# A change to a kernel

A Trainium2 kernel in raw Bass. Each change is traced through the code before it is run; then its result is given, and at the end why.

## The inputs

From the reference program:

~~~python
kernel_name = 'mk_conv_seq_d1_conv_nhwc192_r2_188ace'
~~~

The reference program's inputs, by name, type and shape:

~~~text
x: float32 [8, 64, 64, 96]
L0_conv_u_w: float32 [288, 96]
L0_conv_u_b: float32 [288]
L0_conv_v_w: float32 [288, 96]
L0_conv_v_b: float32 [288]
L0_conv_o_w: float32 [96, 288]
L0_conv_o_b: float32 [96]
L0_conv_rpe1_pos_w: float32 [256, 1]
L0_conv_rpe1_pos_b: float32 [256]
L0_conv_rpe1_lw: float32 [3, 256, 256]
L0_conv_rpe1_lb: float32 [3, 256]
L0_conv_rpe1_out_w: float32 [288, 256]
L0_conv_rpe1_out_b: float32 [288]
L0_conv_rpe2_pos_w: float32 [256, 1]
L0_conv_rpe2_pos_b: float32 [256]
L0_conv_rpe2_lw: float32 [3, 256, 256]
L0_conv_rpe2_lb: float32 [3, 256]
L0_conv_rpe2_out_w: float32 [288, 256]
L0_conv_rpe2_out_b: float32 [288]
~~~

## The kernel

This version passes the check below. Parts that the changes do not touch are left out, as marked.

~~~python
import itertools
import concourse.bass as bass
from concourse import mybir
from contextlib import ExitStack
IMAGES, HEIGHT, WIDTH, E = 8, 64, 64, 96
D = 288
RPE, LAYERS = 256, 3
EPS = 1e-8
P = 128
H = P // 2
NB = 4
STEPS = HEIGHT // 2
HALVES = IMAGES // NB
ALL_STEPS = HALVES * STEPS
KE = E + 1
NCH = 3
KW = (P, P, D - 2 * P)
REST = 3 * KW[2]
UNIT = 8
UNITS = D // UNIT
RC = RPE // P
TOK = NB * P
CH = 4
CHUNKS = STEPS // CH
PAIRS = 4
STAGES = 3
EARLY = 256
ROOT_GUESS = 0x1FBD1DF5
def tno_kernel(nc, x, x_eT, u_wT, u_b, v_wT, v_b, o_wT, o_b, pos_w, pos_b, lwT, lb, out_wT, out_b, out):
    f32, f32r, i32 = mybir.dt.float32, mybir.dt.float32r, mybir.dt.int32
    ALU, ACT, AX = mybir.AluOpType, mybir.ActivationFunctionType, mybir.AxisListType
    ctx = ExitStack()
    with ctx:
        base = -(-nc.sbuf_base // 32) * 32
        def place(name, shape, offset, dtype=f32):
            return nc.alloc_sbuf_tensor_at(name, shape, dtype, offset=base + offset)
        V_BYTES = STEPS * D * NB * 4
        v = place("v", [P, D // 2, STEPS * NB, 2], 0)
        free_rows = place("free_rows", [P, D // 2, 2, P], 0)
        def rows(first, count, width=P, partitions=slice(0, P)):
            return free_rows[partitions, first:first + count, 1, 0:width]
        CHUNK_ROWS = CH * NB
        FREE_CHUNKS = CHUNKS // 2
        LW = FREE_CHUNKS * CHUNK_ROWS
        OW = LW + 2 * LAYERS * RC * RC
        OB = OW + 2 * RC * NCH
        RH = OB + 2 * NCH
        RSQ, RIN, W_RAW = RH + 2 * RC, RH + 4 * RC, RH + 6 * RC
        X_FREE = W_RAW + 2 * NCH
        assert X_FREE + CHUNK_ROWS <= D // 2
        def lw_row(n, o, layer, c):
            return LW + ((n * RC + o) * LAYERS + layer) * RC + c
        def by_network(first):
            return rows(first, 2 * RC).rearrange("p (n c) k -> p n c k", n=2)
        r_h, r_sq, r_in = by_network(RH), by_network(RSQ), by_network(RIN)
        V = V_BYTES
        U_BYTES = D * NB * 4
# ... lines 58 to 60 left out
        XHL = [22528, 32768]
        xh = [place(f"xh{k}", [KE, TOK], V + XHL[k], f32r) for k in range(2)]
        xl = [place(f"xl{k}", [KE, TOK], V + XHL[k] + 2048, f32r) for k in range(2)]
# ... lines 64 to 68 left out
        def x_chunk(c):
            if c < FREE_CHUNKS:
                return rows(CHUNK_ROWS * c, CHUNK_ROWS, E)
            if c == FREE_CHUNKS:
# ... lines 73 to 79 stand in the diff
        x_sq = place("x_sq", [P, CH * NB, E], V + 43008)
        r_a = place("r_a", [P, 2, D], V + 50688)
        r_diag = place("r_diag", [P, 2, P], V + 52992)
        r_pos = place("r_pos", [P, P], V + 54016)
        r_ones = place("r_ones", [P, P], V + 54528)
        r_posi = place("r_posi", [P, P], V + 55040, i32)
        wo_raw = place("wo_raw", [P, NCH, E], V + 20608)
        r_pw = place("r_pw", [P, 2, 2, RC], V + 20480)
        r_lb = place("r_lb", [P, 2, LAYERS, RC], V + 20512)
        K = V + 55552
        wv = place("wv", [KE, 2, D], K, f32r)
        wu = place("wu", [KE, 2, D], K + 2304, f32r)
        wo = place("wo", [P, 5, E], K + 4608, f32r)
        minus = place("minus", [P, 1], K + 6528)
        ident = place("ident", [P, P], K + 6560)
        swap = place("swap", [P, P], K + 7072)
        rn = place("rn", [P, ALL_STEPS * NB], K + 7584)
        n_tmp = place("n_tmp", [P, 3, CH * NB + 2], K + 8608)
        assert base + K + 8832 <= nc.sbuf_usable_end
        def u_tile(half, r):
            return u_out if half or r % 2 else u_in[:, 2]
        ps = ctx.enter_context(nc.psum_tensor("ps", [P, 8, 512], f32))
# ... lines 102 to 107 stand in the diff
            return ctx.enter_context(nc.semaphore(name))
        x_first_loaded, x_all_loaded = sem("x_first_loaded"), sem("x_all_loaded")
        weights_loaded, wo_loaded, wo_split = sem("weights_loaded"), sem("wo_loaded"), sem("wo_split")
        w_split, w_lows = sem("w_split"), sem("w_lows")
        pos_loaded, rpe_loaded = sem("pos_loaded"), sem("rpe_loaded")
        zeroed, consts_ready, positions = sem("zeroed"), sem("consts_ready"), sem("positions")
        dve_chain, norm_chain = sem("dve_chain"), sem("norm_chain")
        rpe_squared, rpe_summed, rpe_diag = sem("rpe_squared"), sem("rpe_summed"), sem("rpe_diag")
        rpe_spread, rpe_normed, rpe_layer = sem("rpe_spread"), sem("rpe_normed"), sem("rpe_layer")
        a_ready, a_stored = sem("a_ready"), sem("a_stored")
        xn_loaded, squared, norms_summed, norms_ready = (
            sem("xn_loaded"), sem("squared"), sem("norms_summed"), sem("norms_ready"))
        xa_loaded = [sem(f"xa_loaded{k}") for k in range(2)]
        x_scaled, x_transposed, xh_ready, xl_ready = (
            sem("x_scaled"), sem("x_transposed"), sem("xh_ready"), sem("xl_ready"))
        projected, silu_done = sem("projected"), sem("silu_done")
        rows_set, g_rows_set = sem("rows_set"), sem("g_rows_set")
        ua_stored = [sem(f"ua_stored{k}") for k in range(2)]
        ub_stored = sem("ub_stored")
        u_loaded = [sem(f"u_loaded{k}") for k in range(CH)]
        ug_part, ug_ready, y_transposed = sem("ug_part"), sem("ug_ready"), sem("y_transposed")
        gh_ready, gl_ready = sem("gh_ready"), sem("gl_ready")
        o_projected, o_ready = sem("o_projected"), sem("o_ready")
        xe_loaded = [[sem(f"xe_loaded{h}{k}") for k in range((2, CH)[h])] for h in range(2)]
        o_stored = [[sem(f"o_stored{h}{k}") for k in range((2, CH)[h])] for h in range(2)]
        stage_loaded = [sem(f"stage_loaded{k}") for k in range(STAGES)]
# ... lines 134 to 141 stand in the diff
        def wait(engine, semaphore, count):
            if isinstance(count, int) and count <= 0:
                return
            engine.wait_ge(semaphore, count)
        def chunks(engine, body, alone=1, after=None, tail=2):
            for c in range(alone):
                body(c, c == 0, False)
            if after:
                after()
            with engine.Fori(alone, CHUNKS - tail) as c:
                body(c, False, False)
            for c in range(CHUNKS - tail, CHUNKS):
# ... lines 154 to 160 stand in the diff
            def rows_of(half, step, steps, i):
                j, first = step // (STEPS // 2), STEPS * half + 2 * (step % (STEPS // 2))
                return x[first:first + 2 * steps].rearrange("s (q c) (j i e) -> j i c (s q) e", q=2, j=2, i=2)[j, i]
            def tokens_of(array, half, step):
                j, first = step // (STEPS // 2), STEPS * half + 2 * (step % (STEPS // 2))
                return array[first:first + 2].rearrange("s e (j m) -> j e s m", j=2)[j]
            def load_x_all(c):
# ... lines 168 to 179 stand in the diff
                                 ).then_inc(weights_loaded, 16)
            load_x_all(1)
            sp.dma_start(r_lb[:], lb).then_inc(rpe_loaded, 16)
# ... lines 183 to 203 left out
            def load_norms(j):
                sp.wait_ge(norms_summed, 1 + CHUNKS + j)
                for i in range(2):
                    sp.dma_start(x_n[H * i:H * i + H], rows_of(1, CH * j, CH, i)).then_inc(xn_loaded, 16)
# ... lines 208 to 210 left out
            def load_u(half, t, r):
                sp.dma_start(u_in[:, r % CH].rearrange("p n c -> p (n c)"),
                             u_dram[half, bass.ds(t, 1)].rearrange("s p m -> p (s m)")).then_inc(u_loaded[r % CH], 16)
# ... lines 214 to 226 left out
            def load_stage(half, n):
                k = n % STAGES
                if n >= STAGES:
                    sp.wait_ge(toepA_ready, UNITS * half + n - STAGES + 1)
                    sp.wait_ge(toepB_ready, 2 * (UNITS * half + n - STAGES + 1))
# ... lines 232 to 238 stand in the diff
                    load_x_all(c + 3)
# ... lines 240 to 246 stand in the diff
                    if 0 <= part < A_PARTS:
                        store_a(part)
# ... lines 249 to 279 stand in the diff
            def phase_b0():
                sp.wait_ge(x_transposed, STEPS + 1)
# ... lines 282 to 329 left out
        def _(pool):
# ... lines 331 to 336 left out
            for k in range(2):
                nc.gpsimd.tensor_copy(swap[:, H * k:H * k + H], ident[:, H - H * k:P - H * k]).then_inc(consts_ready, 1)
            nc.gpsimd.iota(r_posi[:], pattern=[[-1, P]], base=WIDTH - 1, channel_multiplier=0).then_inc(positions, 1)
            pool.wait_ge(positions, 1)
            nc.gpsimd.tensor_copy(r_pos[:], r_posi[:]).then_inc(positions, 1)
            def scale(xs, source, r):
# ... lines 343 to 349 stand in the diff
                pool.wait_ge(norms_ready, CHUNKS + chunk + 2)
                pool.wait_ge(xa_loaded[r % 2], 32 * loads)
                scale(STEPS + t, xa[r % 2][:], r)
# ... lines 353 to 377 stand in the diff
            for c in range(CHUNKS):
                phase_a(c, c == 0, c == CHUNKS - 1)
            def zero(tile, count):
                for k in range(2):
                    nc.gpsimd.memset(tile[H * k:H * k + H, :, H - H * k:P - H * k], 0.0).then_inc(toep_zeroed, 1)
# ... lines 383 to 423 left out
        def _(act):
            def high_x(xs, r, bank=X_BANK):
                act.wait_ge(x_transposed, xs + 1)
                wait(act, projected, PAIRS * (xs - 1))
                nc.scalar.copy(xh[r % 2][0:E], ps[0:E, bank]).then_inc(xh_ready, 1)
# ... lines 429 to 444 stand in the diff
                if k < 2:
                    nc.scalar.copy(tile[:, 2 * k], ps[:, bank]).then_inc(gh_ready, 1)
                else:
                    w = KW[2]
                    nc.scalar.copy(tile[0:w, 4], ps[0:w, bank]).then_inc(gh_ready, 1)
                    nc.scalar.copy(tile[2 * w:3 * w, 4], ps[0:w, bank]).then_inc(gh_ready, 1)
            act.wait_ge(weights_loaded, 4 * 16)
            for n, w in enumerate((wv, wu)):
                nc.scalar.copy(w[:, 0].rearrange("p (h q) -> p h q", h=NCH), rows(W_RAW + NCH * n, NCH, E, slice(0, KE))
                               ).then_inc(w_split, 1)
            high_x(0, 0)
# ... lines 456 to 471 stand in the diff
                    act.wait_ge(vt_transposed, N + 1)
                    wait(act, conv_done, N - 1)
                    nc.scalar.copy(vt[n % 2][:], ps[:, VT_BANK:VT_BANK + 2].rearrange("p b (c m) -> p (b c) m", m=P)
                                   ).then_inc(vt_ready, 1)
                def evacuate_y(n):
                    act.wait_ge(conv_done, UNITS * half + n + 1)
# ... lines 478 to 484 stand in the diff
                                       ).then_inc(conv_out, 1)
                evacuate_vt(0)
                for n in range(UNITS):
# ... lines 488 to 524 left out
        def _(dve):
            links = [0]
            def link(instruction):
                links[0] += 1
                instruction.then_inc(dve_chain, 1)
                dve.wait_ge(dve_chain, links[0])
# ... lines 531 to 544 left out
            def norms(first_step, steps, batch, layer=None):
                cols = steps * NB
                wide = cols if layer is None else cols + 2
                total, root, inv = (n_tmp[:, k, 0:wide] for k in range(3))
                small = [lambda: nc.vector.tensor_scalar(total[:, 0:cols], total[:, 0:cols], 1.0 / E, None, ALU.mult)]
                small += inverse(total, root, inv)
                small += [lambda: nc.vector.reciprocal(rn[:, bass.ds(first_step * NB, cols)], root[:, 0:cols])]
                links = len(small) - 1
                def piece(k):
                    if k == 0:
# ... lines 555 to 561 stand in the diff
                    if k == links and layer is not None:
                        link(nc.vector.reciprocal(inv[:, cols:wide], root[:, cols:wide]))
                        for n in range(2):
                            nc.vector.tensor_scalar(r_diag[:, n], ident[:], inv[:, cols + n:cols + n + 1], None,
                                                    ALU.mult).then_inc(rpe_diag, 1)
                return [lambda k=k: piece(k) for k in range(len(small))]
            def sum_squares(steps, x2, batch, squares):
# ... lines 569 to 577 stand in the diff
                return norms(STEPS + CH * j, CH, 1 + CHUNKS + j)
            def run(pieces):
                for piece in pieces:
                    piece()
            def rpe_square():
                nc.vector.tensor_tensor(out=rows(RSQ, 2 * RC), in0=rows(RH, 2 * RC), in1=rows(RH, 2 * RC), op=ALU.mult
                                        ).then_inc(rpe_squared, 1)
            def rpe_norm(layer):
# ... lines 586 to 633 stand in the diff
                for c in range(RC):
# ... lines 635 to 660 stand in the diff
                nc.vector.tensor_copy(wo[:, 0:4:2], wo_raw[:, 0:2]).then_inc(wo_split, 1)
                nc.vector.tensor_copy(wo[0:REST + 2, 4], wo_raw[0:REST + 2, 2]).then_inc(wo_split, 1)
                nc.vector.tensor_scalar(minus[bias], ident[bias, REST + 1:REST + 2], -1.0, None, ALU.mult
# ... lines 664 to 669 left out
                nc.vector.scalar_tensor_tensor(out=wo[bias, 4], in0=wo[bias, 4].bitcast(f32), scalar=minus[bias],
                                               in1=wo_raw[bias, 2], op0=ALU.mult, op1=ALU.add).then_inc(wo_split, 1)
            split_wo()
            def phase_c(half):
                def toeplitz(axis, n):
                    N = UNITS * half + n
# ... lines 676 to 689 stand in the diff
                    add_x(0, STEPS - 1, STEPS - 1, 16 * (STEPS // 2))
                dve.wait_ge(projected, PAIRS * STEPS * (half + 1))
# ... lines 692 to 695 left out
                else:
                    dve.wait_ge(ua_stored[1], 16 * (STEPS // 2))
                toeplitz(1, 1)
                for n in range(UNITS):
# ... lines 700 to 718 stand in the diff
                dve.wait_ge(gh_ready, (NCH + 1) * m + (k + 1 if k < 2 else k + 2))
# ... lines 720 to 724 left out
            def add_x(half, t, r, loads):
# ... lines 726 to 729 left out
                bank = O_BANK if half == 0 else 6 + r % 2
# ... lines 731 to 758 left out
            chunks(dve, body1)
            for t in range(STEPS - 2, STEPS):
# ... lines 761 to 798 stand in the diff
                wait(pe, xl_ready, xs)
# ... lines 800 to 817 stand in the diff
                    last = nc.tensor.transpose(columns[:, n // 2, n % 2], u_in[:, r % CH, n, k * P:k * P + KW[k]], ident[:])
                last.then_inc(y_transposed, 1)
            def project_out(m, tile, bank, free, which=range(NCH)):
                for k in which:
# ... lines 822 to 824 left out
                    if k < NCH - 1:
                        for s, (gp, wp) in enumerate(SPLIT):
                            nc.tensor.matmul(ps[0:E, bank], wo[:, 2 * k + wp], tile[:, 2 * k + gp],
                                             start=(k + s == 0), stop=False)
# ... lines 829 to 860 stand in the diff
                    wait(pe, vt_ready, N)
                    for c in range(UNIT):
                        last = nc.tensor.transpose(ps[:, VT_BANK + c // NB, (c % NB) * P:(c % NB + 1) * P],
                                                   v[:, UNIT // 2 * n + c // 2, :, c % 2], (ident, swap)[c // NB][:])
                    last.then_inc(vt_transposed, 1)
                def along_columns(n):
# ... lines 867 to 870 left out
                    for c in range(NB):
                        for i, o, b in ((0, 0, 0), (1, 1, 0), (0, 1, 1), (1, 0, 1)):
                            of, to, ch = slice(H * i, H * i + H), slice(H * o, H * o + H), NB * b + c
# ... lines 874 to 900 left out
            def body0(c, first, last):
                for r in range(CH):
                    t = CH * c + r
                    xs = STEPS + t
                    start = first and r == 0
                    banks = [Y_BANK + (NCH * r + k) % 2 for k in range(NCH)]
                    if start:
# ... lines 908 to 914 stand in the diff
                        transpose_g(0, t, r, k, banks[k], 0 if start else NCH * t + (k - 1))
                    if not start:
# ... lines 917 to 940 stand in the diff
                        project_out(STEPS + t - 1, g1[(r + 1) % 2], 6 + (r + 1) % 2, 0 if first and r < 3 else STEPS + t - 2)
# ... lines 942 to 976 left out
~~~

## The check

Each version is built for the chip and then run in the instruction-level simulator with its race detector on. The run must end, and the outputs must be finite and agree with the reference within bounds. A version can fail by a data race, a semaphore race, a deadlock, NaN or inf, wrong values, a read of memory that it has not written, or a refusal by the build. The simulator fills memory that was never written with NaN and refuses most reads of bytes that still belong to an earlier tile.

## Change 1, to the kernel above

~~~diff
--- before.py
+++ after.py
@@ -73,7 +73,9 @@
                 return free_rows[:, X_FREE:X_FREE + CHUNK_ROWS, 1, P - E:P]
             return x_late[c - FREE_CHUNKS - 1][:]
         x_n = place("x_n", [P, CH * NB, E], V + 22528)
-        stage = [place(f"stage{k}", [P, 2, H, UNIT], V + U_BYTES * k) for k in range(STAGES)]
+        stage_place = [place(f"stage{k}", [P, 2, H, UNIT], V + U_BYTES * k) for k in range(CH)]
+        STAGE_PLACES = ((0, 1, 3), (0, 1, 2))
+        stage = [[stage_place[k] for k in places] for places in STAGE_PLACES]
         toepA = [place(f"toepA{k}", [P, UNIT, H], V + (50688, 52736)[k]) for k in range(2)]
         toepB = [place(f"toepB{k}", [P, UNIT, P], V + (32768, 28672)[k]) for k in range(2)]
         vt = [place(f"vt{k}", [P, UNIT, P], V + (36864, 45056)[k]) for k in range(2)]
@@ -102,6 +104,9 @@
         X_BANK, O_BANK, Y_BANK = 6, 7, 4
         VT_BANK = 4
         SET_BANK = [0, 2]
+        A_SETS, R_BANK = 3, 7
+        def pair_banks(half, t, pair):
+            return 2 * ((PAIRS * t + pair) % A_SETS if half == 0 else pair % 2)
         u_dram = nc.dram_tensor("u_dram", (HALVES, STEPS, P, D * NB), f32, kind="Internal").ap()
         a_dram = nc.dram_tensor("a_dram", (2, UNITS, P, UNIT), f32, kind="Internal").ap()
         def sem(name):
@@ -134,8 +139,11 @@
         toepA_ready, toepB_ready = sem("toepA_ready"), sem("toepB_ready")
         vt_transposed, vt_ready = sem("vt_transposed"), sem("vt_ready")
         toep_zeroed = sem("toep_zeroed")
-        columns_done, conv_done, conv_out = sem("columns_done"), sem("conv_done"), sem("conv_out")
-        WARM = 30
+        columns_done, conv_done = sem("columns_done"), sem("conv_done")
+        conv_out, conv_crossed = sem("conv_out"), sem("conv_crossed")
+        FIRST = 2
+        HIGH_FROM = LAYERS + 2
+        WARM = (12, 34, 8)
         A_UNITS = 4
         A_PARTS = UNITS // A_UNITS
         RPE_LOADS = 1 + 2 * (RC + RC + 1)
@@ -154,7 +162,12 @@
                 body(c, False, c == CHUNKS - 1)
         Y_PARTS, TILES = 3, 4
         def conv_through(engine, half, unit):
-            engine.wait_ge(conv_out, Y_PARTS * (UNITS * half + unit + 1))
+            before = half * (Y_PARTS * (UNITS - 1) + 1)
+            if unit < UNITS - 1:
+                engine.wait_ge(conv_out, before + Y_PARTS * (unit + 1))
+            else:
+                engine.wait_ge(conv_out, before + Y_PARTS * unit + 1)
+                engine.wait_ge(conv_crossed, 2 * (half + 1))
         block = ctx.enter_context(nc.Block())
         @block.sync
         def _(sp):
@@ -168,12 +181,12 @@
                 wait(sp, x_all_loaded, 32 * c)
                 for i in range(2):
                     sp.dma_start(x_chunk(c)[H * i:H * i + H], rows_of(0, CH * c, CH, i)).then_inc(x_all_loaded, 16)
-            for first, steps, loaded in ((0, 1, x_first_loaded), (1, CH - 1, x_all_loaded)):
+            sp.dma_start(r_pw[:, 0], pos_w).then_inc(pos_loaded, 16)
+            sp.dma_start(r_pw[:, 1], pos_b).then_inc(pos_loaded, 16)
+            for first, steps, loaded in ((0, FIRST, x_first_loaded), (FIRST, CH - FIRST, x_all_loaded)):
                 for i in range(2):
                     sp.dma_start(x_chunk(0)[H * i:H * i + H, NB * first:NB * (first + steps)],
                                  rows_of(0, first, steps, i)).then_inc(loaded, 16)
-            sp.dma_start(r_pw[:, 0], pos_w).then_inc(pos_loaded, 16)
-            sp.dma_start(r_pw[:, 1], pos_b).then_inc(pos_loaded, 16)
             for n, (weight, bias) in enumerate(((v_wT, v_b), (u_wT, u_b))):
                 for array, partitions in ((weight, slice(0, E)), (bias, slice(E, KE))):
                     sp.dma_start(rows(W_RAW + NCH * n, NCH, E, partitions), array.rearrange("p (h q) -> p h q", h=NCH)
@@ -232,7 +245,7 @@
                 src = a_dram[0, n]
                 runs = bass.AP(src.tensor, src.offset, [[UNIT, H], [UNITS * P * UNIT, 2], [1, H * UNIT]])
                 for i in range(2):
-                    sp.dma_start(stage[k][H * i:H * i + H].rearrange("p a k c -> p a (k c)"), runs
+                    sp.dma_start(stage[half][k][H * i:H * i + H].rearrange("p a k c -> p a (k c)"), runs
                                  ).then_inc(stage_loaded[k], 16)
             def phase_a(c, first, last):
                 if c + 3 < CHUNKS:
@@ -240,7 +253,7 @@
                 for r in range(CH):
                     if last and r == 1:
                         sp.wait_ge(a_stored, 32 * A_PARTS)
-                        for n in range(2):
+                        for n in range(STAGES):
                             load_stage(0, n)
                     store_u(0, CH * c + r, u_tile(0, r), ua_stored[r % 2])
                     part = CH * (c - LAYERS - 1) + r
@@ -249,31 +262,27 @@
             for c in range(CHUNKS):
                 phase_a(c, c == 0, c == CHUNKS - 1)
             def phase_c(half):
-                if half == 0:
-                    sp.wait_ge(ua_stored[0], 16 * (STEPS // 2))
-                    load_stage(0, 2)
-                    sp.wait_ge(ua_stored[1], 16 * (STEPS // 2))
-                    load_norms(0)
                 for n in range(STAGES, UNITS):
                     load_stage(half, n)
-                    if half == 0 and n % 4 == 2 and 0 < n // 4 < CHUNKS:
+                    if half == 0 and n == STAGES + 1:
+                        for k in range(2):
+                            sp.wait_ge(ua_stored[k], 16 * (STEPS // 2))
+                        load_u(0, 2, 2)
+                        load_norms(0)
+                    if half == 0 and n % 4 == 3 and 0 < n // 4 < CHUNKS:
                         load_norms(n // 4)
                 if half == 0:
                     sp.wait_ge(norms_summed, 1 + 2 * CHUNKS)
                     load_xa(0, 0)
                     load_xa(1, 1)
+                else:
+                    sp.wait_ge(ub_stored, 16 * STEPS)
+                    load_u(1, 3, 3)
                 for k in range(STAGES):
                     n = UNITS - STAGES + k
                     sp.wait_ge(toepA_ready, UNITS * half + n + 1)
                     sp.wait_ge(toepB_ready, 2 * (UNITS * half + n + 1))
-                    if k == 0:
-                        if half:
-                            sp.wait_ge(ub_stored, 16 * STEPS)
-                        else:
-                            sp.wait_ge(ua_stored[1], 16 * (STEPS // 2))
-                    load_u(half, k, k)
-                sp.wait_ge(columns_done, TILES * (UNITS * half + UNITS - 1))
-                load_u(half, 3, 3)
+                    load_u(half, STAGE_PLACES[half][k], STAGE_PLACES[half][k])
                 sp.wait_ge(columns_done, TILES * (UNITS * half + UNITS))
                 for k in range((2, CH)[half]):
                     load_xe(half, k, k)
@@ -343,7 +352,7 @@
                 factor = rn[:, bass.ds(xs * NB, NB)].unsqueeze(2).to_broadcast([P, NB, E])
                 nc.gpsimd.tensor_tensor(out=xa[r % 2][:], in0=source, in1=factor, op=ALU.mult).then_inc(x_scaled, 1)
             def scale_a0(t, c, r):
-                pool.wait_ge(norms_ready, c + 2 if t else 1)
+                pool.wait_ge(norms_ready, 1 if isinstance(t, int) and t < FIRST else c + 2)
                 wait(pool, x_transposed, t - 1)
                 scale(t, x_chunk(c)[:, NB * r:NB * (r + 1)], r)
             def scale_a1(t, loads, chunk, r):
@@ -353,25 +362,28 @@
             def square(source, target):
                 nc.gpsimd.tensor_tensor(out=target, in0=source, in1=source, op=ALU.mult).then_inc(squared, 1)
             def square_a0(c, r):
-                if r == 0 or c == 0:
+                if r == 0:
                     pool.wait_ge(x_all_loaded, 32 * (c + 1))
                     pool.wait_ge(norms_summed, c + 1)
                 square(x_chunk(c)[:, NB * r:NB * (r + 1)], x_sq[:, NB * r:NB * (r + 1)])
             def square_a1(j):
                 pool.wait_ge(xn_loaded, 32 * (j + 1))
                 square(x_n[:], x_n[:])
-            scale_a0(0, 0, 0)
-            for r in range(1, CH - 1):
-                square_a0(0, r)
-            for r in range(CH - 2):
+            def split_low(n, w):
+                pool.wait_ge(w_split, n + 1)
+                nc.gpsimd.tensor_tensor(out=w[:, 1].rearrange("p (h q) -> p h q", h=NCH),
+                                        in0=rows(W_RAW + NCH * n, NCH, E, slice(0, KE)),
+                                        in1=w[:, 0].rearrange("p (h q) -> p h q", h=NCH).bitcast(f32), op=ALU.subtract
+                                        ).then_inc(w_lows, 1)
+            for t, (n, w) in enumerate(((0, wv), (1, wu))):
+                scale_a0(t, 0, t)
+                split_low(n, w)
+            for r in range(CH):
                 square_a0(1, r)
             def phase_a(c, first, last):
                 for r in range(CH):
-                    if not (first and r == 0):
+                    if not (first and r < FIRST):
                         scale_a0(CH * c + r, c, r)
-                    if first and r == 1:
-                        square_a0(1, CH - 2)
-                        square_a0(1, CH - 1)
                     if c < CHUNKS - 2:
                         for k in (((), (), (0,), (1, 2, 3)) if first else ((), (0,), (1,), (2, 3)))[r]:
                             square_a0(c + 2, k)
@@ -429,16 +441,17 @@
             def silu(xs, pair, target, source):
                 act.wait_ge(projected, PAIRS * xs + (pair + 1))
                 nc.scalar.activation(target, source, ACT.Silu).then_inc(silu_done, 1)
-            def projection(pair):
-                return ps[:, 2 * (pair % 2):2 * (pair % 2) + 2, 0:D]
+            def projection(half, t, pair):
+                bank = pair_banks(half, t, pair)
+                return ps[:, bank:bank + 2, 0:D]
             def silu_v(half, t, pair):
                 if half:
                     act.wait_ge(ug_ready, t + 1)
                 silu(STEPS * half + t, pair, v[:, :, bass.ds(t * NB + 2 * pair, 2)],
-                     projection(pair).rearrange("p n (c e) -> p c n e", e=2))
+                     projection(half, t, pair).rearrange("p n (c e) -> p c n e", e=2))
             def silu_u(half, t, pair, tile, stored, count):
                 wait(act, stored, count)
-                silu(STEPS * half + t, 2 + pair, tile[:, 2 * pair:2 * pair + 2], projection(pair))
+                silu(STEPS * half + t, 2 + pair, tile[:, 2 * pair:2 * pair + 2], projection(half, t, 2 + pair))
             def high_g(m, k, bank, tile, free):
                 act.wait_ge(y_transposed, NCH * m + (k + 1))
                 wait(act, o_projected, free)
@@ -456,16 +469,18 @@
             def phase_a(c, first, last):
                 for r in range(CH):
                     t = CH * c + r
-                    start = first and r == 0
-                    if not start and not (last and r == CH - 1):
+                    opening = first and r < FIRST
+                    if not opening and not (last and r == CH - 1):
+                        if c < HIGH_FROM:
+                            high_x(t + 1, r + 1)
+                    for pair in range(2):
+                        silu_v(0, t, pair)
+                    if opening:
                         high_x(t + 1, r + 1)
                     for pair in range(2):
-                        silu_v(0, t, pair)
-                    for pair in range(2):
-                        silu_u(0, t, pair, u_tile(0, r), ua_stored[r % 2], 16 * (2 * c + r // 2) if isinstance(c, int) else 32 * c + 16 * (r // 2))
-                    if start:
-                        high_x(1, 1)
-            chunks(act, phase_a)
+                        silu_u(0, t, pair, u_tile(0, r), ua_stored[r % 2], 16 * (2 * c + r // 2))
+            for c in range(CHUNKS):
+                phase_a(c, c == 0, c == CHUNKS - 1)
             def phase_c(half):
                 def evacuate_vt(n):
                     N = UNITS * half + n
@@ -478,7 +493,7 @@
                     bank, pair, pairs = SET_BANK[n % 2], UNIT // 2 * n, UNIT // 4
                     nc.scalar.copy(v[:, pair:pair + pairs],
                                    ps[:, bank].rearrange("p (c e m) -> p c m e", e=2, m=P)).then_inc(conv_out, 1)
-                    for i in range(2):
+                    for i in range(2 if n < UNITS - 1 else 0):
                         to, of = slice(H * i, H * i + H), slice(H - H * i, P - H * i)
                         nc.scalar.copy(v[to, pair + pairs:pair + 2 * pairs],
                                        ps[of, bank + 1].rearrange("p (c e m) -> p c m e", e=2, m=P)
@@ -555,7 +570,7 @@
                         dve.wait_ge(norms_summed, batch + 1)
                         if layer is not None:
                             dve.wait_ge(rpe_summed, layer + 1)
-                            nc.vector.tensor_scalar(total[:, cols:wide], ps[:, 7, 0:2 * P:P], 1.0 / RPE, None, ALU.mult)
+                            nc.vector.tensor_scalar(total[:, cols:wide], ps[:, R_BANK, 0:2 * P:P], 1.0 / RPE, None, ALU.mult)
                     else:
                         dve.wait_ge(norm_chain, links * batch + k)
                     small[k]().then_inc(norm_chain if k < links else norms_ready, 1)
@@ -569,9 +584,9 @@
                 dve.wait_ge(squared, squares)
                 nc.vector.reduce_sum(n_tmp[:, 0, 0:steps * NB], x2, axis=AX.X).then_inc(norms_summed, 1)
             def sum_a0(c):
-                sum_squares(CH, x_sq[:], c + 1, CH * (c + 1) - 1)
+                sum_squares(CH, x_sq[:], c + 1, CH * c)
             def sum_a1(j):
-                sum_squares(CH, x_n[:], 1 + CHUNKS + j, CH * CHUNKS + j)
+                sum_squares(CH, x_n[:], 1 + CHUNKS + j, CH * (CHUNKS - 1) + j + 1)
             def norms_a0(c, layer=None):
                 return norms(CH * c, CH, c + 1, layer)
             def norms_a1(j):
@@ -586,48 +601,35 @@
                 dve.wait_ge(rpe_spread, layer + 1)
                 for c in range(RC):
                     nc.vector.scalar_tensor_tensor(out=r_in[:, :, c], in0=r_h[:, :, c], scalar=0.0,
-                                                   in1=ps[:, 4, 0:2 * P].rearrange("p (n k) -> p n k", n=2),
+                                                   in1=ps[:, R_BANK, 0:2 * P].rearrange("p (n k) -> p n k", n=2),
                                                    op0=ALU.max, op1=ALU.mult).then_inc(rpe_normed, 1)
             def rpe_finish(layer):
                 if layer == 0:
                     dve.wait_ge(rpe_loaded, RPE_LOADS * 16)
                 dve.wait_ge(rpe_layer, layer + 1)
                 for n in range(2):
-                    if layer == LAYERS:
-                        nc.vector.tensor_copy(r_a[:, n], ps[:, 4 + n, 0:D]).then_inc(a_ready, 1)
-                    else:
-                        for c in range(RC):
-                            last = nc.vector.tensor_scalar(
-                                r_h[:, n, c], ps[:, 5, (RC * n + c) * P:(RC * n + c + 1) * P],
-                                r_lb[:, n, layer, c:c + 1], None, ALU.add)
-                if layer < LAYERS:
-                    link(last)
-                    rpe_square()
+                    for c in range(RC):
+                        last = nc.vector.tensor_scalar(
+                            r_h[:, n, c], ps[:, R_BANK, (RC * n + c) * P:(RC * n + c + 1) * P],
+                            r_lb[:, n, layer, c:c + 1], None, ALU.add)
+                link(last)
+                rpe_square()
+            def rpe_out(n):
+                dve.wait_ge(rpe_layer, LAYERS + 1 + n)
+                nc.vector.tensor_copy(r_a[:, n], ps[:, R_BANK, 0:D]).then_inc(a_ready, 1)
             def low_x(xs, r, bank=X_BANK):
                 dve.wait_ge(xh_ready, xs + 1)
                 nc.vector.tensor_tensor(out=xl[r % 2][0:E], in0=ps[0:E, bank], in1=xh[r % 2][0:E].bitcast(f32),
                                         op=ALU.subtract).then_inc(xl_ready, 1)
-            def square_x(r):
-                x_step = x_chunk(0)[:, NB * r:NB * (r + 1)]
-                return nc.vector.tensor_tensor(out=x_sq[:, NB * r:NB * (r + 1)], in0=x_step, in1=x_step, op=ALU.mult)
-            dve.wait_ge(x_first_loaded, 32)
-            link(square_x(0))
-            nc.vector.reduce_sum(n_tmp[:, 0, 0:NB], x_sq[:, 0:NB], axis=AX.X).then_inc(norms_summed, 1)
-            run(norms(0, 1, 0))
-            def split_low(n, w):
-                dve.wait_ge(w_split, n + 1)
-                nc.vector.tensor_tensor(out=w[:, 1].rearrange("p (h q) -> p h q", h=NCH),
-                                        in0=rows(W_RAW + NCH * n, NCH, E, slice(0, KE)),
-                                        in1=w[:, 0].rearrange("p (h q) -> p h q", h=NCH).bitcast(f32), op=ALU.subtract
-                                        ).then_inc(w_lows, 1)
-            split_low(0, wv)
-            dve.wait_ge(x_all_loaded, 32)
-            square_x(CH - 1).then_inc(squared, 1)
-            dve.wait_ge(squared, CH - 1)
-            nc.vector.reduce_sum(n_tmp[:, 0, 0:(CH - 1) * NB], x_sq[:, NB:CH * NB], axis=AX.X).then_inc(norms_summed, 1)
-            low_x(0, 0)
-            split_low(1, wu)
-            run(norms(1, CH - 1, 1))
+            def high_x(xs, r, bank=X_BANK):
+                dve.wait_ge(x_transposed, xs + 1)
+                dve.wait_ge(projected, PAIRS * (xs - 1))
+                nc.vector.tensor_copy(xh[r % 2][0:E], ps[0:E, bank]).then_inc(xh_ready, 1)
+            def squares_of(first, steps):
+                tiles = slice(NB * first, NB * (first + steps))
+                link(nc.vector.tensor_tensor(out=x_sq[:, tiles], in0=x_chunk(0)[:, tiles], in1=x_chunk(0)[:, tiles],
+                                             op=ALU.mult))
+                nc.vector.reduce_sum(n_tmp[:, 0, 0:steps * NB], x_sq[:, tiles], axis=AX.X).then_inc(norms_summed, 1)
             dve.wait_ge(pos_loaded, 2 * 16)
             dve.wait_ge(positions, 2)
             for n in range(2):
@@ -635,26 +637,47 @@
                     last = nc.vector.tensor_scalar(r_h[:, n, c], r_pos[:], r_pw[:, 0, n, c:c + 1],
                                                    r_pw[:, 1, n, c:c + 1], ALU.mult, ALU.add)
             link(last)
+            rpe_square()
+            dve.wait_ge(x_first_loaded, 32)
+            squares_of(0, FIRST)
+            run(norms(0, FIRST, 0))
+            dve.wait_ge(x_all_loaded, 32)
+            squares_of(FIRST, CH - FIRST)
+            low_x(0, 0)
+            opening = norms(FIRST, CH - FIRST, 1, 0)
+            run(opening[:9])
+            low_x(1, 1)
+            run(opening[9:])
             def phase_a(c, first, last):
                 networks = isinstance(c, int) and c <= LAYERS
                 for r in range(CH):
-                    if not (last and r == CH - 1):
+                    if not (last and r == CH - 1) and not (first and r == 0):
+                        if not isinstance(c, int) or c >= HIGH_FROM:
+                            high_x(CH * c + (r + 1), r + 1)
                         low_x(CH * c + (r + 1), r + 1)
                     if first and r == 0:
-                        rpe_square()
                         sum_a0(1)
                     if r == 0 and not last:
-                        pieces = norms_a0(c + 1, c if networks else None)
+                        pieces = norms_a0(c + 1, c if networks and not first else None)
                     if r < 2 and not last:
                         half_way = len(pieces) // 2
-                        run(pieces[half_way * r:half_way * (r + 1)])
+                        if first:
+                            half_way = (0, len(pieces))[r]
+                            run(pieces[0:half_way])
+                        else:
+                            run(pieces[half_way * r:half_way * (r + 1)])
                     if networks and r == 2:
                         rpe_norm(c)
                     if networks and r == 3:
-                        rpe_finish(c)
+                        if c < LAYERS:
+                            rpe_finish(c)
+                        else:
+                            rpe_out(0)
+                    if isinstance(c, int) and c == LAYERS + 1 and r == 0:
+                        rpe_out(1)
                     if r == 3 and not (isinstance(c, int) and c >= CHUNKS - 2):
                         sum_a0(c + 2)
-            chunks(dve, phase_a, LAYERS + 1)
+            chunks(dve, phase_a, LAYERS + 2)
             def split_wo():
                 w, bias = KW[2], slice(REST, REST + 2)
                 dve.wait_ge(wo_loaded, 6 * 16)
@@ -676,14 +699,14 @@
                     dve.wait_ge(stage_loaded[n % STAGES], 32 * ((UNITS // STAGES) * half + n // STAGES + 1))
                     if axis == 0:
                         nc.vector.tensor_copy(
-                            toepA[n % 2][:], stage[n % STAGES][:, axis].rearrange("p k c -> p c k")[:, :, ::-1]
+                            toepA[n % 2][:], stage[half][n % STAGES][:, axis].rearrange("p k c -> p c k")[:, :, ::-1]
                         ).then_inc(toepA_ready, 1)
                         return
                     for k in range(2):
                         rows = slice(H * k, H * k + H)
                         nc.vector.tensor_copy(
                             toepB[n % 2][rows, :, rows],
-                            stage[n % STAGES][rows, axis].rearrange("p k c -> p c k")[:, :, ::-1]
+                            stage[half][n % STAGES][rows, axis].rearrange("p k c -> p c k")[:, :, ::-1]
                         ).then_inc(toepB_ready, 1)
                 toeplitz(0, 0)
                 if half:
@@ -700,19 +723,26 @@
                     if n + 2 < UNITS:
                         dve.wait_ge(columns_done, TILES * (UNITS * half + n + 1))
                         toeplitz(0, n + 2)
-                    if half == 0 and n % 4 == 2 and n // 4 < CHUNKS:
+                    if half == 0 and n % 4 == 3 and n // 4 < CHUNKS:
                         sum_a1(n // 4)
                         pieces = iter(norms_a1(n // 4))
-                    if half == 0 and n >= 2:
+                    if half == 0 and n >= 3:
                         run(itertools.islice(pieces, 4))
                     if n + 2 < UNITS:
                         dve.wait_ge(conv_done, UNITS * half + n + 1)
                         toeplitz(1, n + 2)
                 if half == 0:
                     set_x_rows(0)
+                dve.wait_ge(conv_done, UNITS * (half + 1))
+                n = UNITS - 1
+                for i in range(2):
+                    to, of = slice(H * i, H * i + H), slice(H - H * i, P - H * i)
+                    nc.vector.tensor_copy(v[to, UNIT // 2 * n + UNIT // 4:UNIT // 2 * (n + 1)],
+                                          ps[of, SET_BANK[n % 2] + 1].rearrange("p (c e m) -> p c m e", e=2, m=P)
+                                          ).then_inc(conv_crossed, 1)
+                if half == 0:
                     low_x(STEPS, 0)
             def set_rows(half, tiles):
-                dve.wait_ge(conv_done, UNITS * (half + 1))
                 for tile in tiles:
                     nc.vector.memset(tile[REST:REST + 2, 4].bitcast(f32), 1.0).then_inc(g_rows_set, 1)
             def low_g(m, k, bank, tile):
@@ -761,38 +791,38 @@
                 add_x(1, t, t, 16 * CHUNKS)
         @block.tensor
         def _(pe):
-            def rpe_part(layer, r):
-                if r == 0:
-                    if layer == 0:
-                        pe.wait_ge(rpe_loaded, RPE_LOADS * 16)
-                        pe.wait_ge(zeroed, 2)
-                    pe.wait_ge(rpe_squared, layer + 1)
-                    for n in range(2):
+            def rpe_sums(layer):
+                pe.wait_ge(rpe_squared, layer + 1)
+                for n in range(2):
+                    for c in range(RC):
+                        last = nc.tensor.matmul(ps[:, R_BANK, n * P:n * P + 1], r_sq[:, n, c], r_ones[:, 0:1],
+                                                start=(c == 0), stop=(c == RC - 1))
+                last.then_inc(rpe_summed, 1)
+            def rpe_spreads(layer):
+                pe.wait_ge(rpe_diag, 2 * (layer + 1))
+                for n in range(2):
+                    last = nc.tensor.matmul(ps[:, R_BANK, n * P:(n + 1) * P], r_ones[:], r_diag[:, n],
+                                            start=True, stop=True)
+                last.then_inc(rpe_spread, 1)
+            def rpe_layers(layer):
+                if layer == 0:
+                    pe.wait_ge(rpe_loaded, RPE_LOADS * 16)
+                pe.wait_ge(rpe_normed, RC * (layer + 1))
+                for n in range(2):
+                    for o in range(RC):
                         for c in range(RC):
-                            last = nc.tensor.matmul(ps[:, 7, n * P:(n + 1) * P], r_sq[:, n, c], r_ones[:],
+                            last = nc.tensor.matmul(ps[:, R_BANK, (RC * n + o) * P:(RC * n + o + 1) * P],
+                                                    free_rows[:, lw_row(n, o, layer, c), 1], r_in[:, n, c],
                                                     start=(c == 0), stop=(c == RC - 1))
-                    last.then_inc(rpe_summed, 1)
-                elif r == 2:
-                    pe.wait_ge(rpe_diag, 2 * (layer + 1))
-                    for n in range(2):
-                        last = nc.tensor.matmul(ps[:, 4, n * P:(n + 1) * P], r_ones[:], r_diag[:, n],
-                                                start=True, stop=True)
-                    last.then_inc(rpe_spread, 1)
-                elif r == 3:
-                    pe.wait_ge(rpe_normed, RC * (layer + 1))
-                    for n in range(2):
-                        if layer < LAYERS:
-                            for o in range(RC):
-                                for c in range(RC):
-                                    last = nc.tensor.matmul(ps[:, 5, (RC * n + o) * P:(RC * n + o + 1) * P],
-                                                            free_rows[:, lw_row(n, o, layer, c), 1], r_in[:, n, c],
-                                                            start=(c == 0), stop=(c == RC - 1))
-                        else:
-                            for c in range(RC):
-                                nc.tensor.matmul(ps[:, 4 + n, 0:D], r_in[:, n, c], rows(OW + NCH * (RC * n + c), NCH, E),
-                                                 start=(c == 0), stop=False)
-                            last = nc.tensor.matmul(ps[:, 4 + n, 0:D], r_ones[0:1], rows(OB + NCH * n, NCH, E, slice(0, 1)), start=False, stop=True)
-                    last.then_inc(rpe_layer, 1)
+                last.then_inc(rpe_layer, 1)
+            def rpe_result(n):
+                pe.wait_ge(rpe_normed, RC * (LAYERS + 1))
+                wait(pe, a_ready, n)
+                for c in range(RC):
+                    nc.tensor.matmul(ps[:, R_BANK, 0:D], r_in[:, n, c], rows(OW + NCH * (RC * n + c), NCH, E),
+                                     start=(c == 0), stop=False)
+                nc.tensor.matmul(ps[:, R_BANK, 0:D], r_ones[0:1], rows(OB + NCH * n, NCH, E, slice(0, 1)),
+                                 start=False, stop=True).then_inc(rpe_layer, 1)
             SPLIT = ((0, 0), (1, 0), (0, 1))
             def transpose_x(xs, r, bank=X_BANK):
                 pe.wait_ge(x_scaled, xs + 1)
@@ -800,18 +830,22 @@
                 for n in range(NB):
                     last = nc.tensor.transpose(ps[0:E, bank, n * P:(n + 1) * P], xa[r % 2][:, n], ident[:])
                 last.then_inc(x_transposed, 1)
-            def project(xs, r, pair):
+            def project(half, xs, r, pair):
                 pe.wait_ge(xl_ready, xs + 1)
-                wait(pe, silu_done, PAIRS * xs + (pair - 1))
+                wait(pe, silu_done, PAIRS * xs + pair + 1 - (A_SETS if half == 0 else 2))
                 w = (wv, wu)[pair // 2]
+                bank = pair_banks(half, xs, pair)
                 for n in range(2 * (pair % 2), 2 * (pair % 2) + 2):
                     for k, (xp, wp) in enumerate(SPLIT):
-                        last = nc.tensor.matmul(ps[:, n, 0:D], (xh, xl)[xp][r % 2][:, n * P:(n + 1) * P],
+                        last = nc.tensor.matmul(ps[:, bank + n % 2, 0:D], (xh, xl)[xp][r % 2][:, n * P:(n + 1) * P],
                                                 w[:, wp], start=(k == 0), stop=(k == len(SPLIT) - 1))
                 last.then_inc(projected, 1)
-            def transpose_g(half, t, r, k, bank, free):
+            def transpose_g(half, t, r, k, bank, free, early=False):
                 m = STEPS * half + t
-                pe.wait_ge(ug_ready, m + 1)
+                if early:
+                    pe.wait_ge(ug_part, half + 1)
+                else:
+                    pe.wait_ge(ug_ready, m + 1)
                 wait(pe, gl_ready, free)
                 columns = ps[0:KW[k], bank].rearrange("p (s i q c) -> p s q i c", s=2, i=2, q=2)
                 for n in range(NB):
@@ -829,32 +863,42 @@
                     else:
                         nc.tensor.matmul(ps[0:E, bank], wo[0:REST + 2, 4], tile[0:REST + 2, 4],
                                          start=False, stop=True).then_inc(o_projected, 1)
+            def warm(count):
+                for _ in range(count):
+                    nc.tensor.transpose(ps[:, VT_BANK, 0:P], ident[:], ident[:])
             pe.wait_ge(consts_ready, 3)
-            for _ in range(WARM):
-                nc.tensor.transpose(ps[:, O_BANK, 0:P], ident[:], ident[:])
+            warm(WARM[0])
+            pe.wait_ge(zeroed, 2)
+            rpe_sums(0)
+            warm(WARM[1])
             transpose_x(0, 0)
+            warm(WARM[2])
             pe.wait_ge(rows_set, 4)
             pe.wait_ge(w_lows, 1)
             def phase_a(c, first, last):
                 for r in range(CH):
                     t = CH * c + r
-                    start = first and r == 0
-                    if start:
-                        for pair in range(PAIRS):
-                            if pair == 2:
-                                pe.wait_ge(w_lows, 2)
-                            project(t, r, pair)
-                    if not (last and r == CH - 1):
+                    opening = first and r < FIRST
+                    if not opening and not (last and r == CH - 1):
                         transpose_x(t + 1, r + 1)
-                    networks = isinstance(c, int) and c <= LAYERS
-                    if networks and not (first and r < 2):
-                        rpe_part(c, r)
-                    if not start:
-                        for pair in range(PAIRS):
-                            project(t, r, pair)
-                    if first and r == 1:
-                        rpe_part(0, 0)
-            chunks(pe, phase_a, LAYERS + 1)
+                    if c <= LAYERS and r == 0 and c:
+                        rpe_sums(c)
+                    if c <= LAYERS and r == 2:
+                        rpe_spreads(c)
+                    if c < LAYERS and r == 3:
+                        rpe_layers(c)
+                    if c == LAYERS and r == 3:
+                        rpe_result(0)
+                    if c == LAYERS + 1 and r == 0:
+                        rpe_result(1)
+                    for pair in range(PAIRS):
+                        if first and r == 0 and pair == 2:
+                            pe.wait_ge(w_lows, 2)
+                        project(0, t, r, pair)
+                        if opening and pair == 1:
+                            transpose_x(t + 1, r + 1)
+            for c in range(CHUNKS):
+                phase_a(c, c == 0, c == CHUNKS - 1)
             def phase_c(half):
                 def transpose_v(n):
                     N = UNITS * half + n
@@ -908,7 +952,7 @@
                         pe.wait_ge(rows_set, 6)
                         for pair in range(2):
                             conv_through(pe, 0, UNITS - 2 + pair)
-                            project(xs, r, pair)
+                            project(1, xs, r, pair)
                     elif not (last and r == CH - 1):
                         transpose_x(xs + 1, r + 1)
                     for k in range(2):
@@ -917,24 +961,27 @@
                         if first and r == 1:
                             pe.wait_ge(rows_set, 8)
                         for pair in range(2):
-                            project(xs, r, pair)
+                            project(1, xs, r, pair)
                     transpose_g(0, t, r, 2, banks[2], NCH * t + 1)
-                    project(xs, r, 2)
+                    project(1, xs, r, 2)
                     if start:
                         pe.wait_ge(g_rows_set, 1)
                         pe.wait_ge(wo_split, 6)
                     project_out(t, g, O_BANK, t, range(2))
-                    project(xs, r, 3)
+                    project(1, xs, r, 3)
                     project_out(t, g, O_BANK, t, (2,))
                     if start:
                         transpose_x(xs + 1, 1)
             def body1(c, first, last):
                 for r in range(CH):
                     t = CH * c + r
-                    if first and r == 0:
-                        conv_through(pe, 1, UNITS - 1)
+                    start = first and r == 0
+                    if start:
+                        conv_through(pe, 1, UNITS - 2)
                     for k in range(NCH):
-                        transpose_g(1, t, r, k, NCH * (r % 2) + k, 0 if first and r < 2 else NCH * (STEPS - 2) + NCH * t + (k + 1))
+                        if start and k == 2:
+                            conv_through(pe, 1, UNITS - 1)
+                        transpose_g(1, t, r, k, NCH * (r % 2) + k, 0 if first and r < 2 else NCH * (STEPS - 2) + NCH * t + (k + 1), start and k < 2)
                     if first and r == 1:
                         pe.wait_ge(g_rows_set, 3)
                     if not (first and r == 0):
~~~

### Trace

1. Inventory, in diff order.
   - `stage_place`: four places 4608 B apart. Half 0 uses 0, 1, 3; half 1 uses 0, 1, 2.
   - `pair_banks`: three bank pairs (0/1, 2/3, 4/5) in half 0, two in half 1. `R_BANK` = 7.
   - New `conv_crossed`, `FIRST` = 2, `HIGH_FROM` = 5, `WARM` tuple; `conv_through` recounted.
   - Sync: position loads first, the first x load is two steps, three stages prefetched, `load_norms` and `load_u` moved.
   - Pool: `split_low` taken over from DVE; squares of chunk 0 dropped.
   - ACT: all chunks unrolled, `high_x` only for c < 5, last unit's crossed copies dropped.
   - DVE: rpe reads bank 7, new `high_x`, `squares_of`, `rpe_out`, recounted `squared`, crossed copies added.
   - PE: `rpe_*` split up, `project` takes `half`, `transpose_g` takes `early`.

2. Projection banks. With g = 4t+pair, the set is g % 3 and `project` waits silu_done >= g+1-3 = g-2, so pairs 0..g-3 are out. g-3 is the last user of that set. ACT runs pairs 0, 1, 2, 3 in order and reads `projection(half, t, 2 + pair)`, hence the same bank. In half 1 the wait is g-1 with two sets. `ps[:, bank + n % 2]` gives n=2,3 the offsets 0,1, which fit.

3. Opening, possible deadlock? PE: warm, `rpe_sums(0)` needs rpe_squared 1, which DVE gives before any x. `transpose_x(0)` needs norms_ready 1. Pool does scale 0, split wv, scale 1 (norms_ready >= 1, x_transposed >= 0), split wu. ACT does high_x(0), silus 0 and 1, then high_x(1), which needs x_transposed 2; PE issues `transpose_x(1)` after pair 1. Project 0 needs xl_ready 1; DVE does `low_x(0, 0)` before `opening[:9]`. `low_x(1, 1)` needs only ACT's high_x(1). `transpose_x(2)` needs scale 2, norms_ready 2, and so `opening[9:]`. No cycle.

4. Pair 3 of t=0 needs silu_done 1. g=5 needs 3, which comes from silu_u after high_x(1); that wait is already met by then.

5. Counts. Pool squares chunks 1..7, 4 each: 28. `sum_a0(c)` waits 4c: 4, 8, ..., 28. `sum_a1(j)` waits 28+j+1. norms_summed: two in the opening plus seven gives 9, and `load_norms(0)` waits 9. Chunk 2's first square waits norms_summed 3, given by `sum_a0(1)`. `x_sq` is therefore not overwritten early.

6. Norm pieces. Batch 0 covers rn columns 0..7, batch 1 columns 8..15 with layer 0. At c=0, r=0 runs `pieces[0:0]` and r=1 runs all of batch 2. Later layers come at c=1..3, so rpe_diag reaches 2(layer+1). Pool waits norms_ready 1 for t<2 and 2 for t=2,3, matching.

7. Bank 7. Sums are read by DVE before rpe_diag; spreads wait rpe_diag; layers wait both `rpe_normed` reads; the next sums wait rpe_squared, issued after `link(last)`. rpe_layer is 3 after the layers, 4 after result 0 and 5 after result 1, against waits of 4 and 5. `rpe_result(1)` waits a_ready 1. DVE's c=4 is an int because `alone` is 5. The one-column sums land on columns 0 and 128, the two that `0:2 * P:P` reads. A second `start` clears bits only after the first group ended.

8. Are the free rows overwritten before `rpe_result(1)`? They are floats 128..255 of each v row pair, hence columns m >= 64, step 16 onward. The result is issued at c=4, r=0 before `project(0, 16, ...)`. ACT's silu of 16 waits `projected`, and the Trainium skill's tensor engine page says matmuls complete in program order. So its reads of `r_in`, OW and OB come first. Pool's W_RAW reads reach ACT through w_lows and PE.

9. Two engines raise xh_ready. ACT covers xs 0..20, DVE 21..31. DVE's first increment follows `low_x(20)`, which waited 21. ACT's next, xs=32, waits x_transposed 33, and that transpose waits xl_ready 32. The increments form one order. DVE's `high_x` waits projected >= 4(xs-1), so PE has finished with the `xh` tile two steps back. Its later `low_x` waits xh_ready, which covers the same-engine read after write.

10. `split_low` on Pool touches SBUF only, partitions 0..96 on each side; each core reads its own partitions. It waits w_split, and ACT waited 64 on weights_loaded. Both are legal.

11. Phase C norms. Sync loads batch 0 after stage 4, which needs only toepA 2 and toepB 4; DVE first needs it at n=3. Batches 1..7 load after stages 7..31. `sum_a1` runs at n=3..31, and four calls of four pieces run for batch 7 at n=31..34. The piece list is partly unseen, but the same four-by-four allowance remains. `x_n` covers V+22528..28672 over `xh[0]`; ua_stored[0] at 256 implies step 30 was projected and stored.

12. Stage places. `u_in[:, 2]` is still the U output tile at the prefetch, and place 3 at 13824..17920 avoids it. Does `x_late` with chunk 7 sit there? The lines that place it are left out, so this stays open. At the end n=33,34,35 release places 0,1,3, and tile 2 was loaded after both ua_stored waits. In half 1, places 0,1,2 are released and tile 3 loads after ub_stored. Each tile is loaded once. The removed `columns_done` wait guarded no printed buffer: vt, toepA and toepB all lie above 28672.

13. conv_out per half is 35·3+1 = 106; `before` = 106·half. Unit 35 waits before+105+1 plus crossed 2(half+1). DVE copies bank 3 while ACT reads bank 2: different banks, both after conv_done. The copies match the old shapes [64, 2, 128, 2]. A raw conv_out count in the omitted PE lines would matter in half 1, but none is printed.

14. Half 1 start. `transpose_g` for k=0,1 writes banks 0,1 (unit 34's set, covered by `conv_through(pe, 1, 34)`) and k=2 writes bank 2, after unit 35. Columns 0..255 match `EARLY`. The ug_part >= 2 count assumes one increment per half; its producer is left out. Does phase C's bank 4/5 transpose collide with silu? Set 4/5 was last used by g=125, a v pair, whose output the transpose itself needs.

15. Weighing: every printed chain closes. The riskiest new access is the stage load into place 3 during the last chunk, whose neighbour `x_late` is unseen. The riskiest printed one is `rpe_result(1)` reading free rows at step 16, closed by `act.wait_ge(projected, PAIRS * xs + (pair + 1))`. The forecast is a pass; if wrong, a data race on place 3 is likeliest.

Verdict before the run: it passes the check (chance of passing: 73 in 100).

### Result

The version passed the check. It also gave the right result on a Trainium2 chip.

## Why change 1 passed

A near version failed with a semaphore race:

~~~text
SemaphoreRace: PE (I-7556) waits for semaphore $172 conv_out >= 105, which can be met by Activation (I-2192) (incremented it to 103), Activation (I-2193) (incremented it to 104), Activation (I-2194) (incremented it to 105) and also by Activation (I-2192) (incremented it to 103), Activation (I-2193) (incremented it to 104), Activation (I-2194) (incremented it to 105), Activation (I-2199) (incremented it to 108): on hardware the wait may pass after either.
~~~

From that version to this one:

~~~diff
--- before.py
+++ after.py
@@ -140,5 +140,6 @@
         vt_transposed, vt_ready = sem("vt_transposed"), sem("vt_ready")
         toep_zeroed = sem("toep_zeroed")
-        columns_done, conv_done, conv_out = sem("columns_done"), sem("conv_done"), sem("conv_out")
+        columns_done, conv_done = sem("columns_done"), sem("conv_done")
+        conv_out, conv_crossed = sem("conv_out"), sem("conv_crossed")
         FIRST = 2
         HIGH_FROM = LAYERS + 2
@@ -162,5 +163,10 @@
         Y_PARTS, TILES = 3, 4
         def conv_through(engine, half, unit):
-            engine.wait_ge(conv_out, Y_PARTS * (UNITS * half + unit + 1))
+            before = half * (Y_PARTS * (UNITS - 1) + 1)
+            if unit < UNITS - 1:
+                engine.wait_ge(conv_out, before + Y_PARTS * (unit + 1))
+            else:
+                engine.wait_ge(conv_out, before + Y_PARTS * unit + 1)
+                engine.wait_ge(conv_crossed, 2 * (half + 1))
         block = ctx.enter_context(nc.Block())
         @block.sync
@@ -734,5 +740,5 @@
                     nc.vector.tensor_copy(v[to, UNIT // 2 * n + UNIT // 4:UNIT // 2 * (n + 1)],
                                           ps[of, SET_BANK[n % 2] + 1].rearrange("p (c e m) -> p c m e", e=2, m=P)
-                                          ).then_inc(conv_out, 1)
+                                          ).then_inc(conv_crossed, 1)
                 if half == 0:
                     low_x(STEPS, 0)
~~~

In the last unit the ACT loop `for i in range(2 if n < UNITS - 1 else 0)` drops the crossed copies, and DVE makes them after `dve.wait_ge(conv_done, UNITS * (half + 1))`. No printed line orders them against ACT's copies of unit 34.

In the near version DVE also raised `conv_out`. For `conv_through(pe, 0, UNITS - 2)` the wait is 3·35 = 105. ACT's 103, 104 and 105 meet it, but two DVE increments could stand in for ACT's last ones. The message shows this looseness: it counts ACT's I-2199 as 108, which is 105 plus two others plus its own, and offers it as another way to meet the wait. The message prints no DVE instruction; that DVE's are the other two is likely, from the changed lines. PE could then pass this wait while ACT still reads unit 34.

Here `.then_inc(conv_crossed, 1)` keeps the engines apart. `conv_out` comes from ACT alone in the printed lines: 105 + 1 = 106 per half. The last unit also waits `conv_crossed` at `2 * (half + 1)`. The rule, that a count must name one set of increments, comes from the message.

The trace in hindsight. The forecast was right. Step 13 decided it: its recount of 106 per half and the separate crossed wait hold. It never says why the second semaphore is needed, namely that two unordered engines would feed the wait for 105.

Step 11 is false in "for batch 7 at n=31..34": `range(UNITS)` ends at 35 and the `islice` call also runs there, so batch 7 gets five calls, n=31..35.

Step 11 rested on partly unseen pieces, step 12 on the unseen place of `x_late`, step 13 on omitted PE lines and step 14 on the unseen producer of `ug_part`. The pass shows no fault at any of these. The closing fear of a race on place 3 did not come true.

To carry over. When part of a unit's copies moves to a second engine, check every wait on the shared semaphore, earlier units' too: if the new engine's increments are ordered neither after such a wait nor after the old engine's increments that it counts, they can fill an earlier count, so give them their own semaphore and recount each wait.
